# Reordering the batch-0 T product in the prologue: part-major passes on the tensor engine, with matching moves in the ACT and DVE programs

A Trainium2 kernel in raw Bass, reviewed for correctness before it was run.

## The reference

~~~python
import numpy as np
import jax
import jax.numpy as jnp
def _softmax(x, axis=-1):
    return jax.nn.softmax(x, axis=axis)
def _gelu(x):
    return jax.nn.gelu(x, approximate=True)
def _silu(x):
    return jax.nn.silu(x)
def _sigmoid(x):
    return jax.nn.sigmoid(x)
def _layernorm(x, axis=-1, eps=1e-05):
    m = jnp.mean(x, axis=axis, keepdims=True)
    v = jnp.var(x, axis=axis, keepdims=True)
    return (x - m) / jnp.sqrt(v + eps)
def _scatter_add(tgt, idx, src, axis=0):
    return tgt.at[idx].add(src)
def _segment_sum(src, seg, n):
    return jax.ops.segment_sum(src, seg, n)
kernel_name = 'mk_decoder_postln_d1_seqx_r2_c65682'
def setup_inputs(seed: int=0):
    np.random.seed(seed)
    _w = jnp.asarray
    def _rec_inputs():
        import jax
        import jax.numpy as jnp
        _rk = jax.random.key(seed)
        x = -0.0002928 + 1 * jax.random.normal(jax.random.fold_in(_rk, 1), (2, 2048, 512), jnp.float32)
        _lenS = 2048 - jax.random.randint(jax.random.fold_in(_rk, 7), (2,), 0, max(1, 2048 // 4) + 1, jnp.int32)
        _lenS2 = 154 - jax.random.randint(jax.random.fold_in(_rk, 8), (2,), 0, max(1, 154 // 4) + 1, jnp.int32)
        _ctx_1024P = jax.random.normal(jax.random.fold_in(_rk, 11), (2, 16, 512), jnp.float32)
        _ctx_1024c = jax.random.dirichlet(jax.random.fold_in(_rk, 511), 0.3 * jnp.ones((16,), jnp.float32), (2, 154))
        _ctx_1024t = jnp.einsum('bsk,bkd->bsd', _ctx_1024c, _ctx_1024P)
        _ctx_1024t = _ctx_1024t * jax.lax.rsqrt(jnp.mean(jnp.square(_ctx_1024t)) + 1e-12) * 0.953939
        ctx_1024 = -1.39393e-06 + 0.999914 * (_ctx_1024t + 0.3 * jax.random.normal(jax.random.fold_in(_rk, 611), (2, 154, 512), jnp.float32))
        _validS = jnp.arange(2048)[None, :] < _lenS[:, None]
        _validS2 = jnp.arange(154)[None, :] < _lenS2[:, None]
        _causal = jnp.tril(jnp.ones((2048, 2048), dtype=bool))
        mask_Bx1xSxS2_ik1 = jnp.where(jnp.broadcast_to(_validS2[:, None, None, :], (2, 1, 2048, 154)), 1, 0).astype(jnp.int32)
        return (x, ctx_1024, mask_Bx1xSxS2_ik1)
    x, ctx_1024, mask_Bx1xSxS2_ik1 = _rec_inputs()
    def _L0_attn_setup():
        import jax, jax.numpy as jnp
        import numpy as np
        B, N, D, H = (2, 1024, 512, 8)
        DH = D // H
        key = jax.random.key(seed)
        k0, k1, k2 = jax.random.split(key, 3)
        s = 1.0 / np.sqrt(D).astype(np.float32)
        return {'x': jax.random.normal(k0, (B, N, D), dtype=jnp.float32), 'w_qkv': jax.random.normal(k1, (3 * D, D), dtype=jnp.float32) * s, 'b_qkv': jnp.zeros((3 * D,), dtype=jnp.float32), 'w_o': jax.random.normal(k2, (D, D), dtype=jnp.float32) * s, 'b_o': jnp.zeros((D,), dtype=jnp.float32)}
    _L0_attn_all = _L0_attn_setup()
    _L0_attn_in = {k: v for k, v in _L0_attn_all.items() if k in ('w_qkv', 'b_qkv', 'w_o', 'b_o')}
    del _L0_attn_all
    def _L0_xattn_setup():
        import jax, jax.numpy as jnp
        import numpy as np
        D_MODEL = 512
        NUM_HEADS = 16
        D_K = D_MODEL // NUM_HEADS
        NEG_INF = -1000000000.0
        def _split_heads(x):
            B, S, _ = x.shape
            return x.reshape(B, S, NUM_HEADS, D_K).transpose(0, 2, 1, 3)
        key = jax.random.key(seed)
        ks = jax.random.split(key, 13)
        B, S = (2, 1024)
        scale = 1.0 / np.sqrt(D_MODEL)
        inp = {'Query': jax.random.normal(ks[0], (B, S, D_MODEL), jnp.float32), 'Key': jax.random.normal(ks[1], (B, S, D_MODEL), jnp.float32), 'Values': jax.random.normal(ks[2], (B, S, D_MODEL), jnp.float32), 'Mask': jax.random.randint(ks[3], (B, 1, S, S), 0, 2, jnp.int32), 'W_q': jax.random.normal(ks[4], (D_MODEL, D_MODEL), jnp.float32) * scale, 'b_q': jnp.zeros((D_MODEL,), jnp.float32), 'W_k': jax.random.normal(ks[5], (D_MODEL, D_MODEL), jnp.float32) * scale, 'b_k': jnp.zeros((D_MODEL,), jnp.float32), 'W_v': jax.random.normal(ks[6], (D_MODEL, D_MODEL), jnp.float32) * scale, 'b_v': jnp.zeros((D_MODEL,), jnp.float32), 'W_o': jax.random.normal(ks[7], (D_MODEL, D_MODEL), jnp.float32) * scale, 'b_o': jnp.zeros((D_MODEL,), jnp.float32)}
        return inp
    _L0_xattn_all = _L0_xattn_setup()
    _L0_xattn_in = {k: v for k, v in _L0_xattn_all.items() if k in ('W_q', 'b_q', 'W_k', 'b_k', 'W_v', 'b_v', 'W_o', 'b_o')}
    del _L0_xattn_all
    def _L0_ffn_setup():
        import jax, jax.numpy as jnp
        import numpy as np
        DIM = 512
        def _reference_tuple_inner(x, W_r, W_k, W_v, mu_r, mu_k):
            B, T, C = x.shape
            x_prev = jnp.concatenate([jnp.zeros((B, 1, C), x.dtype), x[:, :-1, :]], axis=1)
            xr = mu_r * x + (1.0 - mu_r) * x_prev
            xk = mu_k * x + (1.0 - mu_k) * x_prev
            r = jax.nn.sigmoid(jnp.einsum('btc,dc->btd', xr, W_r))
            k = jnp.einsum('btc,dc->btd', xk, W_k)
            k_act = jnp.square(jax.nn.relu(k))
            out = r * jnp.einsum('btc,dc->btd', k_act, W_v)
            new_state = x[:, -1, :]
            return (out, new_state)
        key = jax.random.key(seed)
        ks = jax.random.split(key, 6)
        B, T, C = (8, 1024, DIM)
        x = jax.random.normal(ks[0], (B, T, C), dtype=jnp.float32)
        s = 1.0 / np.sqrt(C)
        W_r = jax.random.uniform(ks[1], (C, C), jnp.float32, -s, s)
        W_k = jax.random.uniform(ks[2], (C, C), jnp.float32, -s, s)
        W_v = jax.random.uniform(ks[3], (C, C), jnp.float32, -s, s)
        mu_r = jax.random.uniform(ks[4], (C,), jnp.float32)
        mu_k = jax.random.uniform(ks[5], (C,), jnp.float32)
        return {'x': x, 'W_r': W_r, 'W_k': W_k, 'W_v': W_v, 'mu_r': mu_r, 'mu_k': mu_k}
    _L0_ffn_all = _L0_ffn_setup()
    _L0_ffn_in = {k: v for k, v in _L0_ffn_all.items() if k in ('W_r', 'W_k', 'W_v', 'mu_r', 'mu_k')}
    del _L0_ffn_all
    return {'x': x, 'ctx_1024': ctx_1024, 'mask_Bx1xSxS2_ik1': mask_Bx1xSxS2_ik1, 'L0_attn_w_qkv': _L0_attn_in['w_qkv'], 'L0_attn_b_qkv': _L0_attn_in['b_qkv'], 'L0_attn_w_o': _L0_attn_in['w_o'], 'L0_attn_b_o': _L0_attn_in['b_o'], 'L0_xattn_W_q': _L0_xattn_in['W_q'], 'L0_xattn_b_q': _L0_xattn_in['b_q'], 'L0_xattn_W_k': _L0_xattn_in['W_k'], 'L0_xattn_b_k': _L0_xattn_in['b_k'], 'L0_xattn_W_v': _L0_xattn_in['W_v'], 'L0_xattn_b_v': _L0_xattn_in['b_v'], 'L0_xattn_W_o': _L0_xattn_in['W_o'], 'L0_xattn_b_o': _L0_xattn_in['b_o'], 'L0_ffn_W_r': _L0_ffn_in['W_r'], 'L0_ffn_W_k': _L0_ffn_in['W_k'], 'L0_ffn_W_v': _L0_ffn_in['W_v'], 'L0_ffn_mu_r': _L0_ffn_in['mu_r'], 'L0_ffn_mu_k': _L0_ffn_in['mu_k']}
def reference(x, ctx_1024, mask_Bx1xSxS2_ik1, L0_attn_w_qkv, L0_attn_b_qkv, L0_attn_w_o, L0_attn_b_o, L0_xattn_W_q, L0_xattn_b_q, L0_xattn_W_k, L0_xattn_b_k, L0_xattn_W_v, L0_xattn_b_v, L0_xattn_W_o, L0_xattn_b_o, L0_ffn_W_r, L0_ffn_W_k, L0_ffn_W_v, L0_ffn_mu_r, L0_ffn_mu_k):
    import jax
    import jax.numpy as jnp
    def _L0_attn_ref(x, w_qkv, b_qkv, w_o, b_o):
        import jax, jax.numpy as jnp
        import numpy as np
        B, N, D, H = (2, 1024, 512, 8)
        DH = D // H
        b, n, d = x.shape
        h = H
        dh = d // h
        qkv = x @ w_qkv.T + b_qkv
        qkv = qkv.reshape(b, n, 3, dh, h)
        qkv = jnp.transpose(qkv, (2, 0, 4, 1, 3))
        q, k, v = (qkv[0], qkv[1], qkv[2])
        attn = jnp.einsum('bhik,bhjk->bhij', q, k)
        out = jnp.einsum('bhik,bhkj->bhij', attn, v)
        out = jnp.transpose(out, (0, 2, 1, 3)).reshape(b, n, d)
        return out @ w_o.T + b_o
    def _L0_xattn_ref(Query, Key, Values, Mask, W_q, b_q, W_k, b_k, W_v, b_v, W_o, b_o):
        import jax, jax.numpy as jnp
        import numpy as np
        D_MODEL = 512
        NUM_HEADS = 16
        D_K = D_MODEL // NUM_HEADS
        NEG_INF = -1000000000.0
        def _split_heads(x):
            B, S, _ = x.shape
            return x.reshape(B, S, NUM_HEADS, D_K).transpose(0, 2, 1, 3)
        q = _split_heads(Query @ W_q.T + b_q)
        k = _split_heads(Key @ W_k.T + b_k)
        v = _split_heads(Values @ W_v.T + b_v)
        scores = jnp.einsum('bhqd,bhkd->bhqk', q, k) / jnp.sqrt(jnp.float32(D_K))
        scores = jnp.where(Mask == 0, jnp.float32(NEG_INF), scores)
        attn = jax.nn.softmax(scores, axis=-1)
        out = jnp.einsum('bhqk,bhkd->bhqd', attn, v)
        B, H, S, Dk = out.shape
        out = out.transpose(0, 2, 1, 3).reshape(B, S, H * Dk)
        return out @ W_o.T + b_o
    def _L0_ffn_ref(x, W_r, W_k, W_v, mu_r, mu_k):
        import jax, jax.numpy as jnp
        import numpy as np
        DIM = 512
        def _reference_tuple_inner(x, W_r, W_k, W_v, mu_r, mu_k):
            B, T, C = x.shape
            x_prev = jnp.concatenate([jnp.zeros((B, 1, C), x.dtype), x[:, :-1, :]], axis=1)
            xr = mu_r * x + (1.0 - mu_r) * x_prev
            xk = mu_k * x + (1.0 - mu_k) * x_prev
            r = jax.nn.sigmoid(jnp.einsum('btc,dc->btd', xr, W_r))
            k = jnp.einsum('btc,dc->btd', xk, W_k)
            k_act = jnp.square(jax.nn.relu(k))
            out = r * jnp.einsum('btc,dc->btd', k_act, W_v)
            new_state = x[:, -1, :]
            return (out, new_state)
        return _reference_tuple_inner(x, W_r, W_k, W_v, mu_r, mu_k)[0]
    x = _layernorm(x + _L0_attn_ref(x, L0_attn_w_qkv, L0_attn_b_qkv, L0_attn_w_o, L0_attn_b_o), axis=-1)
    x = _layernorm(x + _L0_xattn_ref(x, ctx_1024, ctx_1024, mask_Bx1xSxS2_ik1, L0_xattn_W_q, L0_xattn_b_q, L0_xattn_W_k, L0_xattn_b_k, L0_xattn_W_v, L0_xattn_b_v, L0_xattn_W_o, L0_xattn_b_o), axis=-1)
    x = _layernorm(x + _L0_ffn_ref(x, L0_ffn_W_r, L0_ffn_W_k, L0_ffn_W_v, L0_ffn_mu_r, L0_ffn_mu_k), axis=-1)
    return x
_drawn_inputs = setup_inputs
def setup_inputs(seed=0):
    import zlib
    import numpy as np
    out = dict(_drawn_inputs(seed))
    spreads = {'L0_attn_b_qkv': (0.0, 0.1),
     'L0_attn_b_o': (0.0, 0.8),
     'L0_xattn_b_q': (0.0, 0.462),
     'L0_xattn_b_k': (0.0, 0.8),
     'L0_xattn_b_v': (0.0, 0.1),
     'L0_xattn_b_o': (0.0, 0.1)}
    factors = {'L0_ffn_W_r': 2.82, 'L0_ffn_mu_r': 6.838}
    for name, (base, spread) in spreads.items():
        noise = np.random.default_rng([zlib.crc32(name.encode()), seed]).standard_normal(out[name].shape)
        drawn = base * np.exp(spread * noise) if base else spread * noise
        out[name] = jnp.asarray(drawn.astype(out[name].dtype))
    for name, factor in factors.items():
        out[name] = (out[name] * factor).astype(out[name].dtype)
    return out
~~~

## The kernel before

This version passed the check below.

Parts that the change does not touch are left out, as marked.

~~~python
import numpy as np
import concourse.bass as bass
from concourse import mybir
from concourse.alu_op_type import AluOpType as ALU
F32 = mybir.dt.float32
F32R = mybir.dt.float32r
I32 = mybir.dt.int32
ACT = mybir.ActivationFunctionType
P = 128
B, S, D = 2, 2048, 512
KT = D // P
CTX = 154
HEADS, DK = 16, D // 16
HPG = P // DK
HG = HEADS // HPG
GK = HPG * CTX
SELF_DH = 64
GT = 256
TPG = GT // P
NG = B * S // GT
GPB = NG // B
RING = 4
V_TILES = -(-B * CTX // P)
UNITS = HG * TPG
EPS = 1e-5
SCALE = float(DK) ** -0.5
NEG = -float(2.0 ** 100)
HUGE = 3.0e38
WARM = 9
COLS = ("self_bq", "self_bv", "cross_bq", "cross_bk", "mu_r", "mu_k")
LATE_WEIGHTS = ("cross_wo", "ffn_wk", "ffn_wr", "ffn_wv")
ROWS = ("self_bk", "self_bv_row", "self_bo", "cross_bv", "cross_bo")
class Flag:
    def __init__(self, nc, ctx, name, per=1, step=1):
        self.sem, self.per, self.step = ctx.enter_context(nc.semaphore(name)), per, step
        self.up = (self.sem, step)
    def at(self, n, k=None):
        return self.sem, (n * self.per + (self.per if k is None else k)) * self.step
class Map:
    def __init__(self, nc):
# ... lines 41 to 59 left out
def f32(ap):
    return ap.bitcast(F32)
def three_pass(pe, out, sta, mov, first=True, last=True):
    pe.matmul(out, sta[0], mov[0], start=first, stop=False, skip_group_check=True)
    pe.matmul(out, sta[0], mov[1], start=False, stop=False, skip_group_check=True)
    return pe.matmul(out, sta[1], mov[0], start=False, stop=last, skip_group_check=True)
PAIRS = ((0, (0, 1)), (0, (2, 3)), (1, (1, 2)), (2, (2, 3)), (3, (1, 3)))
def head_blocks():
# ... lines 68 to 70 left out
def prologue(nc, io, mem, banks, weights, kv, m_in, xt, x_ring, place):
# ... lines 72 to 87 left out
    u0, u0_two, wq_two = f["u"][0], f["u_two"][0], f["wq_two"]
    g_two, self_wv_two = f["g_two"], f["wv_two"]
    gram = [banks[0:4], banks[4:8]]
    bk = col_sb[:, 3 * KT:4 * KT]
    rows_of = [(r, min(P, B * CTX - r)) for r in range(0, B * CTX, P)]
    TILES = B * S // P
    HALF = TILES // B
# ... lines 95 to 97 left out
    splits = {"self_wv": (f["self_wv"], *self_wv_two), **{name: weights[name] for name in early},
              "self_wq": (f["self_wq"], *wq_two)}
    place_of = list(splits).index
    t_bank, u_bank, m_bank = ([banks[i] for i in x] for x in ((3, 0, 1, 2), (1, 2, 3, 0), (1, 2, 3, 0)))
    s_bank = banks[2], banks[6]
    kv_bank, c_bank, t1_bank = banks[0], banks[7], banks[1]
# ... lines 104 to 119 left out
    with ExitStack() as ctx:
# ... lines 121 to 134 left out
        f_here["self_wq"] = f_here["self_bo"] = flag("self_wq_and_bo_here", 2, 16)
        w_high, w_low = flag("early_w_hi"), flag("early_w_lo")
        xt_here, xt_high, xt_low = flag("first_x_in", 1, 16), flag("first_x_hi"), flag("first_x_lo")
        g_dve, g_act, g_whole = flag("g_dve", KT // 2), flag("g_act", KT // 2 + KT), flag("g_whole", 2 * KT)
        s_mm, s_ok, mirror_mm = flag("s_mm"), flag("s_ok"), flag("mirror_mm")
        t_mm, t_ok, s_part_ok, c_part_ok = flag("t_mm", KT), flag("t_ok", KT), flag("s_part", 1 + KT), flag("c_part_and_u_low", 2 * KT)
        kv_mm, kv_ok, u_mm, u_ok = flag("kv_mm"), flag("kv_ok", 2 * KT), flag("u_mm", KT), flag("u_ok", 2 * KT)
        c_mm, c_ok = flag("c_mm"), flag("c_ok")
# ... lines 143 to 173 left out
        def act_program(act):
            def high(*tiles):
                for j in tiles:
                    act.wait_ge(*x_here[j % RING].at(j // RING))
# ... lines 178 to 181 left out
            def weight_high(name):
                raw, hi, _ = splits[name]
                act.wait_ge(*(w_here if name in early else f_here)[name].at(0))
                act.activation(hi[:], raw[:], ACT.Copy).then_inc(*w_high.up)
            def take_sums(b):
                act.wait_ge(*gram_mm.at((b + 1) * HALF - 1))
                for i in range(1, KT, 2):
                    act.activation(g[b][:, i, :], gram[b][i][:], ACT.Copy).then_inc(*g_act.up)
            def sums_high(b):
                for i in range(KT):
                    act.wait_ge(*g_whole.at(b, i + 1))
                    act.activation(g_two[b][0][:, i, :], g[b][:, i, :], ACT.Copy).then_inc(*g_act.up)
            def load_weight(name):
                act.dma_start(weights[name][0][:], wide(name)).then_inc(*w_here[name].up)
            def load_square(name):
                act.dma_start(f[name][:], wide(name)).then_inc(*f_here[name].up)
            def load_row(name):
                r = ("self_bk", "self_bv", "self_bo").index(name)
                act.dma_start(f[name][:], io["rows"][r:r + 1, :].broadcast_to([P, D])).then_inc(*f_here[name].up)
            def part_high(i):
                act.wait_ge(*part_in[i].at(0))
                act.activation(to_split[i][1], to_split[i][0], ACT.Copy).then_inc(*part_hi.up)
            high(0, 1, 2, 3, 4)
            part_high(0)
            high(5, 6, 7)
            for i in range(1, len(to_split)):
                part_high(i)
            load_square("self_wk")
            load_weight(early[0])
            high(8, 9, 10, 11)
            act.wait_ge(*biases_in.at(0))
            for m in range(KT):
                act.wait_ge(*k_mm.at(0, m + 1))
                act.activation(kt[:, m, :], gram[1][(m - 1) % KT][:, 0:B * CTX], ACT.Identity,
                               bias=bk[:, m:m + 1]).then_inc(*k_ok.up)
            load_square("self_wv")
            load_row("self_bv")
            high(12, 13)
            load_row("self_bk")
            high(14, 15, 16, 17)
            take_sums(0)
            load_weight(early[1])
            high(18, 19)
            load_square("self_wo")
            high(20, 21)
            load_square("self_wq")
            sums_high(0)
            weight_high("self_wv")
            high(22, 23)
            load_row("self_bo")
            high(24, 25)
            for i, name in enumerate((*early, "self_wq")):
                weight_high(name)
                high(2 * i + 26, 2 * i + 27)
            for q in range(KT):
                act.wait_ge(*u_mm.at(0, q + 1))
                act.activation(u0[:, q, :], u_bank[q][:], ACT.Copy).then_inc(*u_ok.up)
            for q in range(KT):
                act.wait_ge(*u_ok.at(0, q + 1))
                act.activation(u0_two[0][:, q, :], u0[:, q, :], ACT.Copy).then_inc(*u_ok.up)
            take_sums(1)
            act.wait_ge(*xt_here.at(0))
            act.activation(xt_hi[:], xt_in[:], ACT.Copy).then_inc(*xt_high.up)
            for i in range(KT):
                act.wait_ge(*m_mm.at(0, i + 1))
                act.activation(t[0][:, i, :], m_bank[i][:], ACT.Copy).then_inc(*m_out.up)
                if i == 0:
                    sums_high(1)
                act.wait_ge(*m_eye.at(0, i + 1))
                act.activation(m_hi[:, i, :], t[0][:, i, :], ACT.Copy).then_inc(*m_high.up)
        def dve_program(dve):
            def low(*tiles):
                for j in tiles:
                    i = j % RING
                    if j in vector_adds:
                        b = j // HALF
                        dve.wait_ge(*x_here[i].at(j // RING))
                        if j:
                            dve.wait_ge(*summed.at(j - 1))
                        else:
                            dve.wait_ge(*made.at(1))
                        dve.tensor_tensor(x_sum[:, b, :], x_sum[:, b, :], x_in[i][:], ALU.add).then_inc(*summed.up)
                    dve.wait_ge(*split_hi.at(j))
                    if j >= RING:
                        dve.wait_ge(*gram_mm.at(j - RING))
                    dve.tensor_tensor(by_k(x_lo[i]), by_k(x_in[i]), f32(x_hi[i]), ALU.subtract).then_inc(*split_lo.up)
            def weight_low(name):
                raw, hi, lo = splits[name]
                dve.wait_ge(*w_high.at(place_of(name)))
                dve.tensor_tensor(lo[:], raw[:], f32(hi[:]), ALU.subtract).then_inc(*w_low.up)
            def take_sums(b):
                dve.wait_ge(*gram_mm.at((b + 1) * HALF - 1))
                for i in range(0, KT, 2):
                    dve.tensor_copy(g[b][:, i, :], gram[b][i][:]).then_inc(*g_dve.up)
            def take_columns(b):
                dve.wait_ge(*s_mm.at(b))
                dve.tensor_copy(f["s_col"][:, b, :], s_bank[b][:, 0:KT]).then_inc(*s_ok.up)
            def take_mirror(b):
                dve.wait_ge(*mirror_mm.at(b))
                for i in range(KT):
                    dve.tensor_tensor(g[b][:, i, :], g[b][:, i, :], gram[b][i][:], ALU.add).then_inc(*g_whole.up)
            def sums_low(b, *parts):
                for i in parts:
                    dve.wait_ge(*g_act.at(b, KT // 2 + i + 1))
                    dve.tensor_tensor(g_two[b][1][:, i, :], g[b][:, i, :], f32(g_two[b][0][:, i, :]),
                                      ALU.subtract).then_inc(*g_whole.up)
            def take_t(*parts):
                for i in parts:
                    dve.wait_ge(*t_mm.at(0, i + 1))
                    dve.scalar_tensor_tensor(t[0][:, i, :], f["self_bv"][:], f["s_col"][:, 0, i:i + 1], t_bank[i][:],
                                             ALU.mult, ALU.add).then_inc(*t_ok.up)
            def part_low(i):
                raw, hi, lo = to_split[i]
                dve.wait_ge(*part_hi.at(0, i + 1))
                dve.tensor_tensor(lo, raw, f32(hi), ALU.subtract).then_inc(*part_lo.up)
            dve.memset(ones[:], 1.0).then_inc(*ones_set.up)
            low(0, 1, 2, 3, 4)
            part_low(0)
            low(5, 6, 7)
            for i in range(1, len(to_split)):
                part_low(i)
            low(8, 9)
            dve.wait_ge(*biases_in.at(0))
            for r, (r0, rn) in enumerate(rows_of):
                dve.wait_ge(*v_mm.at(0, r + 1))
                dve.tensor_tensor(v_raw[0:rn, r, :], gram[1][r][0:rn, :], bv_row[0:rn, :],
                                  ALU.add).then_inc(*v_sum.up)
            low(*range(10, 18))
            take_sums(0)
            low(18, 19)
            take_mirror(0)
            low(20, 21)
            sums_low(0, *range(KT))
            low(22, 23)
            take_columns(0)
            low(24, 25)
            weight_low("self_wv")
            low(26)
            dve.wait_ge(*f_here["self_wv"].at(0))
            dve.wait_ge(*f_here["self_bv"].at(0))
            dve.wait_ge(*s_ok.at(0))
            dve.tensor_scalar(s_part[:], f["self_bv"][:], float(S) / P, None, ALU.mult).then_inc(*s_part_ok.up)
            for k in range(KT):
                dve.wait_ge(*s_part_ok.at(0, k + 1))
                dve.scalar_tensor_tensor(s_part[:], f["self_wv"][:, k, :], f["s_col"][:, 0, k:k + 1], s_part[:],
                                         ALU.mult, ALU.add).then_inc(*s_part_ok.up)
            low(27)
            take_t(0, 1)
            weight_low("cross_wq")
            low(28, 29)
            weight_low("cross_wo")
            take_t(2, 3)
            weight_low("self_wq")
            low(30)
            dve.wait_ge(*kv_mm.at(0))
            for q, r, c in head_blocks():
                dve.tensor_copy(kv_t[0][r, q, r], kv_bank[r, c]).then_inc(*kv_ok.up)
            low(31)
            def c_times(q, at):
                dve.wait_ge(*u_ok.at(0, q + 1))
                if q == 0:
                    dve.tensor_scalar(c_part[:], u0[:, q, :], col_sb[:, q:q + 1], None, ALU.mult).then_inc(*c_part_ok.up)
                else:
                    dve.wait_ge(*c_part_ok.at(0, at))
                    dve.scalar_tensor_tensor(c_part[:], u0[:, q, :], col_sb[:, q:q + 1], c_part[:],
                                             ALU.mult, ALU.add).then_inc(*c_part_ok.up)
            dve.wait_ge(*biases_in.at(0))
            c_times(0, 0)
            c_times(1, 1)
            for q in range(KT):
                dve.wait_ge(*u_ok.at(0, KT + q + 1))
                dve.tensor_tensor(u0_two[1][:, q, :], u0[:, q, :], f32(u0_two[0][:, q, :]), ALU.subtract).then_inc(
                    *c_part_ok.up)
            c_times(2, 2)
            c_times(3, 3 + KT)
            take_sums(1)
            take_mirror(1)
            def add_one(i):
                dve.wait_ge(*m_out.at(0, i + 1))
                dve.tensor_tensor(t[0][:, i, i * P:(i + 1) * P], t[0][:, i, i * P:(i + 1) * P], ident[:],
                                  ALU.add).then_inc(*m_eye.up)
            def take_m(i):
                dve.wait_ge(*m_high.at(0, i + 1))
                dve.tensor_tensor(m_lo[:, i, :], t[0][:, i, :], f32(m_hi[:, i, :]), ALU.subtract).then_inc(*m_low.up)
            add_one(0)
            dve.wait_ge(*xt_high.at(0))
            dve.tensor_tensor(xt_lo[:], xt_in[:], f32(xt_hi[:]), ALU.subtract).then_inc(*xt_low.up)
            take_m(0)
            add_one(1)
            sums_low(1, 0, 1)
            take_m(1)
            sums_low(1, 2, 3)
            add_one(2)
            take_columns(1)
# ... lines 376 to 394 left out
            for b in range(B):
                m = pool.memset(kv_t[b][:], 0.0)
            m.then_inc(*zeroed.up)
            for j in range(len(vector_adds), TILES):
                add(j)
        def pe_program(pe):
            def sums(*tiles):
                for j in tiles:
                    b, i = j // HALF, j % RING
                    pe.wait_ge(*split_lo.at(j))
                    if j == HALF:
                        pe.wait_ge(*k_ok.at(0))
                    pe.wait_ge(*halved.at(j))
                    for r in range(KT):
                        sta = x_hi[i][:, r, :]
                        pe.matmul(gram[b][r][:], sta, x_lo[i][:], start=(j % HALF == 0), stop=False, skip_group_check=True)
                        for row, (c0, c1) in PAIRS:
                            if row == r:
                                p0, p1 = (2 * c + (c != r) for c in (c0, c1))
                                m = pe.matmul(by_k(gram[b][r])[:, c0:c1 + 1:c1 - c0, :], sta,
                                              x_blocks[i][:, p0:p1 + 1:p1 - p0, :], start=False,
                                              stop=((j + 1) % HALF == 0), skip_group_check=True)
                    m.then_inc(*gram_mm.up)
            def mirror(b):
                pe.wait_ge(*g_dve.at(b))
                pe.wait_ge(*g_act.at(b, KT // 2))
                for i in range(KT):
                    for j in range(KT):
                        m = pe.transpose(gram[b][i][:, j * P:(j + 1) * P], g[b][:, j, i * P:(i + 1) * P], ident[:])
                m.then_inc(*mirror_mm.up)
            def columns(b):
                pe.wait_ge(*g_whole.at(b, KT))
                pe.wait_ge(*summed.at((b + 1) * HALF - 1))
                for k in range(KT):
                    m = pe.matmul(s_bank[b][:, k:k + 1], x_sum[:, b, k * P:(k + 1) * P], ones[:, 0:1], start=True, stop=True)
                m.then_inc(*s_mm.up)
            def t_product(*parts):
                for i in parts:
                    if i == 0:
                        for g_part, w_part in ((0, 0), (1, 0), (0, 1)):
                            if w_part:
                                pe.wait_ge(*w_low.at(place_of("self_wv")))
                            for k in range(KT):
                                m = pe.matmul(t_bank[i][:], g_two[0][g_part][:, k, 0:P], self_wv_two[w_part][:, k, :],
                                              start=(g_part + w_part + k == 0), stop=(w_part == 1 and k == KT - 1))
                    else:
                        for k in range(KT):
                            m = three_pass(pe, t_bank[i][:], [x[:, k, i * P:(i + 1) * P] for x in g_two[0]],
                                           [x[:, k, :] for x in self_wv_two], first=(k == 0), last=(k == KT - 1))
                    m.then_inc(*t_mm.up)
            def m_product(i):
                for q in range(KT):
                    m = three_pass(pe, m_bank[i][:], [x[:, q, i * P:(i + 1) * P] for x in wq_two],
                                   [x[:, q, :] for x in u0_two], first=(q == 0), last=(q == KT - 1))
                m.then_inc(*m_mm.up)
            pe.wait_ge(*ones_set.at(0))
            for i in range(WARM):
                pe.matmul(gram[1][i % KT][:, 0:P], ones[:], ones[:], start=True, stop=True)
            sums(*range(2 * RING))
            pe.wait_ge(*part_lo.at(0, 3))
            for r, (r0, rn) in enumerate(rows_of):
                for k in range(KT):
                    m = three_pass(pe, gram[1][r][0:rn, :], [x[:, k, r0:r0 + rn] for x in ctx_two],
                                   [x[:, k, :] for x in wv_two], first=(k == 0), last=(k == KT - 1))
                m.then_inc(*v_mm.up)
            pe.wait_ge(*part_lo.at(0))
            for m4 in range(KT):
                if m4:
                    pe.wait_ge(*v_sum.at(0, m4))
                for k in range(KT):
                    m = three_pass(pe, gram[1][(m4 - 1) % KT][:, 0:B * CTX], [x[:, k, m4 * P:(m4 + 1) * P] for x in wk_two],
                                   [x[:, k, :] for x in ctx_two], first=(k == 0), last=(k == KT - 1))
                m.then_inc(*k_mm.up)
            sums(*range(2 * RING, HALF + 2))
            pe.wait_ge(*zeroed.at(0))
            mirror(0)
            sums(18, 19)
            columns(0)
            sums(20, 21, 22, 23, 24, 25)
            pe.wait_ge(*w_high.at(place_of("self_wv")))
            pe.wait_ge(*g_whole.at(0))
            pe.wait_ge(*s_ok.at(0))
            t_product(0, 1, 2, 3)
            sums(26)
            pe.wait_ge(*t_ok.at(0))
            pe.wait_ge(*s_part_ok.at(0))
            pe.wait_ge(*f_here["self_wk"].at(0))
            pe.wait_ge(*f_here["self_bk"].at(0))
            for q in range(KT):
                cols = slice(q * P, (q + 1) * P)
                for k in range(KT):
                    pe.matmul(kv_bank[:, cols], t[0][:, k, cols], f["self_wk"][:, k, cols], start=(k == 0), stop=False)
                m = pe.matmul(kv_bank[:, cols], s_part[:, cols], f["self_bk"][:, cols], start=False, stop=True)
            m.then_inc(*kv_mm.up)
            sums(27, 28)
            pe.wait_ge(*kv_ok.at(0))
            pe.wait_ge(*f_here["self_wo"].at(0))
            for q in range(KT):
                pe.matmul(u_bank[q][:], kv_t[0][:, q, :], f["self_wo"][:, q, :], start=True, stop=True).then_inc(*u_mm.up)
            sums(29, 30, 31)
            pe.wait_ge(*u_ok.at(0))
            pe.wait_ge(*c_part_ok.at(0, 2 + KT))
            pe.wait_ge(*w_low.at(place_of("self_wq")))
            m_product(0)
            mirror(1)
            m_product(1)
            m_product(2)
            columns(1)
            pe.wait_ge(*c_part_ok.at(0))
            pe.matmul(c_bank[:], ones[:], c_part[:], start=True, stop=True).then_inc(*c_mm.up)
            m_product(3)
            pe.wait_ge(*m_out.at(0, 1))
            pe.wait_ge(*g_whole.at(1))
            for k in range(KT):
                three_pass(pe, t1_bank[:], [x[:, k, 0:P] for x in g_two[1]], [x[:, k, :] for x in self_wv_two],
                           first=(k == 0), last=(k == KT - 1))
        with nc.Block():
            sp_program(nc.sync)
            act_program(nc.scalar)
            dve_program(nc.vector)
# ... lines 515 to 539 left out
def layers(nc, io, mem, tile, psum, weights, kv, m_in, xt, park, fold, out):
    from contextlib import ExitStack
    kt, v_first, v_rest, c_row, bo_row = kv
    col_sb = io["col_sb"]
    g1_two, t1, kv_t1, u1 = (fold[x][1] for x in ("g_two", "t", "kv_t", "u"))
    u1_two, wq_two, wv_two = fold["u_two"][1], fold["wq_two"], fold["wv_two"]
    s_col, s_part, c_part = (fold[x] for x in ("s_col", "s_part", "c_part"))
# ... lines 547 to 553 left out
    bq = col_sb[:, 2 * KT:3 * KT]
    s_bank, t_bank, rv_bank = psum[0:3]
    d0, d1 = (x[:] for x in psum[3:5])
    LAST = NG - 1
# ... lines 558 to 562 left out
    with ExitStack() as ctx:
# ... lines 564 to 574 left out
        row_min, row_sum, row_inv = (mem.place(x, [P, 2, TPG, HPG]) for x in ("row_min", "row_sum", "row_inv"))
        two = {"y": (d1, d0), "x1": (d1, d0), "q": (d0, d1), "o": (d1, d0), "x2": (t_bank, t_bank), "k": (d0, d1), "r": (d1, d0),
               "v": (d0, d1)}
        free = [s_bank[:, i, :] for i in range(HPG)]
        last = {("o", LAST): (d0, d1), ("x2", LAST - 1): (d1, d0), ("r", LAST - 2): (d0, d1), ("r", LAST - 1): free[0:2],
                ("r", LAST): free[0:2], ("x2", LAST): free[2:4]}
        bank = lambda kind, n, i: last.get((kind, n), two[kind])[i]
        m_bank = (d0, d0, d1, d0)
        t1_bank = [*(s_bank[:, i, :] for i in range(1, KT)), rv_bank[:]]
# ... lines 584 to 602 left out
        s_mm = flag("s_mm", HG)
        s_min, p_exp, p_inv, p_norm, t_mm, t_out = (
            flag(x, UNITS) for x in ("s_min", "p_exp", "p_inv", "p_norm", "t_mm", "t_out"))
        rest_mm, rest_out, pv_mm, ot_hi_ok, ot_lo_ok = (
            flag(x, HG) for x in ("rest_mm", "rest_out", "pv_mm", "ot_hi", "ot_lo"))
# ... lines 608 to 612 left out
        out_kept = flag("out_kept", 1, 16)
        parts = ((0, slice(0, D), free[2]), (1, slice(0, D // 2), free[3]), (1, slice(D // 2, D), d0))
        end_mm, end_gated, end_sum, end_stat = (flag(x, len(parts)) for x in ("end_mm", "end_gated", "end_sum", "end_stat"))
        end_mom, end_var, end_rstd, end_ok = (flag(x, TPG) for x in ("end_mom", "end_var", "end_rstd", "end_ok"))
        end_kept = flag("end_kept", TPG, 16)
        def sp_program(sp):
# ... lines 619 to 637 left out
            def load_weight(name):
# ... lines 639 to 641 left out
                sp.dma_start(raw[name][:], io[name].rearrange("(k p) n -> p k n", p=P)).then_inc(*w_here.up)
            def park(*parts):
                i, j = parts[0], parts[-1] + 1
                sp.wait_ge(*fm_eye.at(0, j))
                sp.dma_start(m_park.rearrange("p (k n) -> p k n", k=KT)[:, i:j, :], t1[:, i:j, :]).then_inc(*m_parked.up)
# ... lines 647 to 649 left out
            for n in range(-1, NG + 3):
                a, e = n + 1, n - 2
                if n == 1:
                    sp.wait_ge(*fc_ok.at(0))
                    sp.dma_start(c_park, fold["c_row"][:]).then_inc(*c_parked.up)
                if live(e - 1) and e - 1 < LAST:
                    store(e - 1)
                if live(a) and a % GPB == GPB - 1 and a + 1 < NG:
                    load_batch(batch(a) + 1)
                if live(a + 1):
# ... lines 660 to 675 left out
        def act_program(act):
            def weight_high(name):
                act.wait_ge(*w_here.at(late.index(name)))
                act.activation(w[name][0][:], raw[name][:], ACT.Copy).then_inc(*w_hi_ok.up)
            def take_u(*parts):
                for k in parts:
                    act.wait_ge(*fu_mm.at(0, k + 1))
                    act.activation(u1[:, k, :], (d1, d0)[k % 2][:], ACT.Copy).then_inc(*fu_ok.up)
# ... lines 684 to 715 left out
            def take_turned(n, g, t):
                act.wait_ge(*t_mm.at(n, g * TPG + t + 1))
                if n + g:
                    act.wait_ge(*pv_mm.at(n, g))
                act.activation(pt[:, 0:HPG, t * P:(t + 1) * P], t_bank[:].rearrange("p (c n) -> p c n", c=HPG),
                               ACT.Copy).then_inc(*t_out.up)
            def take_rest(n, g):
# ... lines 723 to 755 left out
            for n in range(-1, LAST):
# ... lines 757 to 790 left out
                elif n == 1:
# ... lines 792 to 803 left out
                    exponentials(n, 3, 1)
                else:
                    if live(n):
                        exponentials(n, 2, 0)
# ... lines 808 to 916 left out
        def dve_program(dve):
            def weight_low(name):
                dve.wait_ge(*w_hi_ok.at(late.index(name)))
                dve.tensor_tensor(w[name][1][:], raw[name][:], f32(w[name][0][:]), ALU.subtract).then_inc(*w_lo_ok.up)
            def take_t(*parts):
                for i in parts:
                    if i:
                        dve.wait_ge(*ft_mm.at(0, i))
# ... lines 925 to 933 left out
            def take_kv():
                dve.wait_ge(*fkv_mm.at(0))
                for k, r, c in head_blocks():
                    dve.tensor_copy(kv_t1[r, k, r], d0[r, c]).then_inc(*fkv_ok.up)
            def bias_u(*parts):
                for k in parts:
                    dve.wait_ge(*fu_ok.at(0, k + 1))
                    if k == 0:
                        dve.tensor_scalar(c_part[:], u1[:, k, :], col_sb[:, k:k + 1], None, ALU.mult).then_inc(*fc_part.up)
                    else:
                        dve.wait_ge(*fc_part.at(0, k))
                        dve.scalar_tensor_tensor(c_part[:], u1[:, k, :], col_sb[:, k:k + 1], c_part[:],
# ... lines 946 to 952 left out
            def take_c():
                dve.wait_ge(*fc_mm.at(0))
                dve.tensor_tensor(fold["c_row"][:], d1[:], fold["self_bo"][:], ALU.add).then_inc(*fc_ok.up)
            def add_one(*parts):
                for i in parts:
                    cols = slice(i * P, (i + 1) * P)
                    dve.wait_ge(*fm_out.at(0, i + 1))
                    dve.tensor_tensor(t1[:, i, cols], t1[:, i, cols], ident[:], ALU.add).then_inc(*fm_eye.up)
            def next_m_low(*parts):
                for k in parts:
                    dve.wait_ge(*m_hi_ok.at(0, k + 1))
                    dve.tensor_tensor(m_lo[:, k, :], m_raw[:, k, :], f32(m_hi[:, k, :]), ALU.subtract).then_inc(*m_lo_ok.up)
# ... lines 965 to 983 left out
            def y_finish(n, t):
                rows = x1[n % 2]
                dve.wait_ge(*y_mm.at(n, t + 1))
                if n == GPB and t == 0:
                    dve.wait_ge(*c_here.at(0))
                dve.tensor_tensor(rows[:, t, :], bank("y", n, t)[:], c_row[:], ALU.add).then_inc(*y_sum.up)
# ... lines 990 to 1019 left out
            def carry(n):
                first, last = x2t[:, :, 0:1], x2t[:, :, GT:GT + 1]
                if n:
                    for g in "rk":
                        dve.wait_ge(*mix_ok[g].at(n - 1))
                if n % GPB == 0:
                    dve.memset(first, 0.0).then_inc(*carried.up)
                else:
                    dve.tensor_copy(first, last).then_inc(*carried.up)
            def difference(n):
                dve.wait_ge(*x2t_out.at(n))
                dve.wait_ge(*carried.at(n))
                dve.tensor_tensor(diff[:], x2t[:, :, 1:1 + GT], x2t[:, :, 0:GT], ALU.subtract).then_inc(*diff_ok.up)
            def blend(n, g):
                c0 = {"k": 5 * KT, "r": 4 * KT}[g]
                dve.wait_ge(*diff_ok.at(n))
                if n == 0 and g == "r":
                    dve.wait_ge(*c_parked.at(0))
                elif n:
# ... lines 1039 to 1067 left out
            def end_finish(i):
                t, cols, to = parts[i]
                st, mo, var, _ = norm[3]
                dve.wait_ge(*r_out.at(LAST, t + 1))
# ... lines 1072 to 1081 left out
                if i != 1:
                    dve.wait_ge(*end_stat.at(0, i + 1))
                    dve.bn_aggr(mo[:, t, :], st[:, 0, :] if t == 0 else st[:].rearrange("p t s -> p (t s)")).then_inc(
                        *end_mom.up)
                    dve.wait_ge(*end_mom.at(0, t + 1))
# ... lines 1087 to 1093 left out
            sum_weights(0)
            take_t(0)
            dve.wait_ge(*setup.at(0))
            for n in range(-1, LAST):
# ... lines 1098 to 1128 left out
                if n == 2:
                    weight_low("ffn_wr")
                if live(f):
                    normalise(2, f, x2[f % 2])
# ... lines 1133 to 1143 left out
                if n == -1:
                    take_t(1)
                if a:
                    make_mask(a)
                if n == 1:
                    add_one(0, 1, 2)
                if n == 2:
                    weight_low("ffn_wv")
                x1t_low(a, 0)
                if n < 2:
# ... lines 1154 to 1160 left out
                if n == -1:
                    make_mask(0)
                    take_t(2)
                    weight_low("ffn_wk")
                    sum_weights(1)
                if live(f):
# ... lines 1167 to 1176 left out
                if live(e):
                    k_low(e, 1)
                if live(f) and n > 1:
                    k_mix_low(f)
                if live(n):
# ... lines 1182 to 1186 left out
                if n == -1:
                    take_t(3)
                if n == 0:
                    take_c()
# ... lines 1191 to 1238 left out
            for h in range(2):
                k_square(LAST, h)
                k_low(LAST, h)
            for i in range(len(parts)):
                end_finish(i)
            for t in range(TPG):
# ... lines 1245 to 1331 left out
        def pe_program(pe):
            def row_product(to, sta, mov, t):
                cols = slice(t * P, (t + 1) * P)
                for k in range(KT):
                    m = three_pass(pe, to[:], (sta[0][:, k, cols], sta[1][:, k, cols]),
                                   (mov[0][:, k, :], mov[1][:, k, :]), first=(k == 0), last=(k == KT - 1))
                return m
            def column_product(to, weight, mov, h):
                for i in range(2):
                    cols = slice((2 * h + i) * P, (2 * h + i + 1) * P)
                    for k in range(KT):
                        m = three_pass(pe, to[:, i * GT:(i + 1) * GT], (weight[0][:, k, cols], weight[1][:, k, cols]),
                                       (mov[0][:, k, :], mov[1][:, k, :]), first=(k == 0), last=(k == KT - 1))
                return m
            def turn(to, rows, t):
                for k in range(KT):
                    m = pe.transpose(to[:, k * P:(k + 1) * P], rows[:, t, k * P:(k + 1) * P], ident[:])
                return m
            def fold_t(*parts):
                for i in parts:
                    for k in range(KT):
                        m = three_pass(pe, t1_bank[i], [x[:, k, i * P:(i + 1) * P] for x in g1_two],
                                       [x[:, k, :] for x in wv_two], first=(k == 0), last=(k == KT - 1))
                    m.then_inc(*ft_mm.up)
            def fold_kv():
# ... lines 1357 to 1364 left out
                m.then_inc(*fkv_mm.up)
            def fold_u(*parts):
                for c in parts:
                    if c < 2:
                        pe.wait_ge(*y_sum.at(1, 1 + c))
                    else:
                        pe.wait_ge(*fu_ok.at(0, c - 1))
                    pe.matmul((d1, d0)[c % 2][:], kv_t1[:, c, :], fold["self_wo"][:, c, :],
# ... lines 1373 to 1377 left out
            def fold_m(i):
# ... lines 1379 to 1383 left out
                elif i == 2:
                    pe.wait_ge(*y_sum.at(2, 1))
                else:
                    pe.wait_ge(*q_out.at(2, 1))
                if i == 0:
                    for w_part, u_part in ((0, 0), (1, 0), (0, 1)):
                        if u_part:
                            pe.wait_ge(*fc_part.at(0))
# ... lines 1392 to 1440 left out
            def transposes(n, g, t):
# ... lines 1442 to 1447 left out
                for h in range(HPG):
                    m = pe.transpose(t_bank[:, h * P:(h + 1) * P], prob[g % 2][:, t, h * CTX:h * CTX + P], ident[:])
                m.then_inc(*t_mm.up)
                if t == TPG - 1:
                    if n + g:
# ... lines 1453 to 1484 left out
            def x2_turn(n, t):
# ... lines 1486 to 1492 left out
                elif t == 0:
                    pe.wait_ge(*t_out.at(n + 1, 2 * TPG if n else 2 * TPG - 1))
                else:
                    pe.wait_ge(*x2t_out.at(n, 1))
# ... lines 1497 to 1692 left out
def decoder_layer(nc, whole, io, out):
    from contextlib import ExitStack
    m_park = nc.dram_tensor("m_scratch", (P, KT * D), F32, kind="Internal").ap()
    c_park = nc.dram_tensor("c_scratch", (P, D), F32, kind="Internal").ap()
# ... lines 1697 to 1718 left out
    KB = 1024
# ... lines 1720 to 1746 left out
    with ExitStack() as ctx:
        psum = [ctx.enter_context(nc.psum_tensor(name, shape, F32)) for name, shape in
# ... lines 1749 to 1753 left out
def kernel(**inputs):
# ... lines 1755 to 1780 left out
    io = {n: nc.dram_tensor(n, v.shape, mybir.dt.from_np(v.dtype), kind="ExternalInput").ap() for n, v in arrays.items()}
    out = nc.dram_tensor("out", (B * S, D), F32, kind="ExternalOutput").ap()
# ... lines 1783 to 1787 left out
~~~

## The change

The change starts the batch-0 product T = G·Wv earlier, right after tile 22 of the Gram sums instead of after tile 25. `t_product` now runs all four output blocks with the high parts first, then the low part of G, then the low part of the weight, so the tensor engine can work while DVE still produces those low parts. ACT splits `self_wv` one tile later, after `high(22)`. DVE takes its low parts, the columns and all four T blocks in an order that matches the new demand.

~~~diff
--- before.py
+++ after.py
@@ -225,10 +225,11 @@
             load_square("self_wo")
             high(20, 21)
             load_square("self_wq")
             sums_high(0)
+            high(22)
             weight_high("self_wv")
-            high(22, 23)
+            high(23)
             load_row("self_bo")
             high(24, 25)
             for i, name in enumerate((*early, "self_wq")):
                 weight_high(name)
@@ -310,34 +311,30 @@
             take_sums(0)
             low(18, 19)
             take_mirror(0)
             low(20, 21)
+            low(22)
             sums_low(0, *range(KT))
-            low(22, 23)
+            weight_low("self_wv")
             take_columns(0)
-            low(24, 25)
-            weight_low("self_wv")
-            low(26)
+            low(23, 24, 25, 26)
             dve.wait_ge(*f_here["self_wv"].at(0))
             dve.wait_ge(*f_here["self_bv"].at(0))
             dve.wait_ge(*s_ok.at(0))
             dve.tensor_scalar(s_part[:], f["self_bv"][:], float(S) / P, None, ALU.mult).then_inc(*s_part_ok.up)
             for k in range(KT):
                 dve.wait_ge(*s_part_ok.at(0, k + 1))
                 dve.scalar_tensor_tensor(s_part[:], f["self_wv"][:, k, :], f["s_col"][:, 0, k:k + 1], s_part[:],
                                          ALU.mult, ALU.add).then_inc(*s_part_ok.up)
-            low(27)
-            take_t(0, 1)
+            take_t(0, 1, 2, 3)
+            low(27, 28)
             weight_low("cross_wq")
-            low(28, 29)
             weight_low("cross_wo")
-            take_t(2, 3)
-            weight_low("self_wq")
-            low(30)
             dve.wait_ge(*kv_mm.at(0))
             for q, r, c in head_blocks():
                 dve.tensor_copy(kv_t[0][r, q, r], kv_bank[r, c]).then_inc(*kv_ok.up)
-            low(31)
+            low(29, 30, 31)
+            weight_low("self_wq")
             def c_times(q, at):
                 dve.wait_ge(*u_ok.at(0, q + 1))
                 if q == 0:
                     dve.tensor_scalar(c_part[:], u0[:, q, :], col_sb[:, q:q + 1], None, ALU.mult).then_inc(*c_part_ok.up)
@@ -427,22 +424,21 @@
                 pe.wait_ge(*summed.at((b + 1) * HALF - 1))
                 for k in range(KT):
                     m = pe.matmul(s_bank[b][:, k:k + 1], x_sum[:, b, k * P:(k + 1) * P], ones[:, 0:1], start=True, stop=True)
                 m.then_inc(*s_mm.up)
-            def t_product(*parts):
-                for i in parts:
-                    if i == 0:
-                        for g_part, w_part in ((0, 0), (1, 0), (0, 1)):
-                            if w_part:
-                                pe.wait_ge(*w_low.at(place_of("self_wv")))
-                            for k in range(KT):
-                                m = pe.matmul(t_bank[i][:], g_two[0][g_part][:, k, 0:P], self_wv_two[w_part][:, k, :],
-                                              start=(g_part + w_part + k == 0), stop=(w_part == 1 and k == KT - 1))
-                    else:
+            def t_product():
+                for g_part, w_part in ((0, 0), (1, 0), (0, 1)):
+                    if g_part:
+                        pe.wait_ge(*g_whole.at(0))
+                    if w_part:
+                        pe.wait_ge(*w_low.at(place_of("self_wv")))
+                    for i in range(KT):
                         for k in range(KT):
-                            m = three_pass(pe, t_bank[i][:], [x[:, k, i * P:(i + 1) * P] for x in g_two[0]],
-                                           [x[:, k, :] for x in self_wv_two], first=(k == 0), last=(k == KT - 1))
-                    m.then_inc(*t_mm.up)
+                            m = pe.matmul(t_bank[i][:], g_two[0][g_part][:, k, i * P:(i + 1) * P],
+                                          self_wv_two[w_part][:, k, :], start=(g_part + w_part + k == 0),
+                                          stop=(w_part == 1 and k == KT - 1))
+                        if w_part:
+                            m.then_inc(*t_mm.up)
             def m_product(i):
                 for q in range(KT):
                     m = three_pass(pe, m_bank[i][:], [x[:, q, i * P:(i + 1) * P] for x in wq_two],
                                    [x[:, q, :] for x in u0_two], first=(q == 0), last=(q == KT - 1))
@@ -469,14 +465,13 @@
             pe.wait_ge(*zeroed.at(0))
             mirror(0)
             sums(18, 19)
             columns(0)
-            sums(20, 21, 22, 23, 24, 25)
+            sums(20, 21, 22)
             pe.wait_ge(*w_high.at(place_of("self_wv")))
-            pe.wait_ge(*g_whole.at(0))
-            pe.wait_ge(*s_ok.at(0))
-            t_product(0, 1, 2, 3)
-            sums(26)
+            pe.wait_ge(*g_act.at(0, KT // 2 + KT))
+            t_product()
+            sums(23, 24, 25, 26)
             pe.wait_ge(*t_ok.at(0))
             pe.wait_ge(*s_part_ok.at(0))
             pe.wait_ge(*f_here["self_wk"].at(0))
             pe.wait_ge(*f_here["self_bk"].at(0))
~~~

## The check

The check is the build for the chip, then a run in the instruction-level simulator with its race detector on. The run must end, and the outputs must be finite and agree with the reference within bounds. The ways it can end:

A. it passes
B. a data race: two accesses to the same memory (SBUF, PSUM or DRAM) that nothing orders, a PSUM bank conflict among them
C. a semaphore race: a wait that different increments can meet, or an increment or clear that is not ordered with a wait and can change what the wait sees
D. deadlock or hang: instructions wait on each other for ever, whether the build finds the cycle, the simulator stops, or the run times out
E. NaN or inf turns up in an output or on the way
F. wrong values: finite, but they differ from the reference by more than the check allows
G. a read of memory that was never written or still holds another tile's data, or an access out of bounds
H. the build refuses the kernel: no space, an operand or instruction that the hardware rules do not allow, or a check of the builder such as low-precision accumulation
I. the chip stops the program with an error

## The review, before the run

**Bank map.** `t_bank` takes banks (3, 0, 1, 2), `s_bank = banks[2], banks[6]`, `kv_bank = banks[0]`, and `gram[0]` is `banks[0:4]`. So `t_bank[3]` and `s_bank[0]` are the same bank, bank 2.

**Least trusted place: bank 2 between `columns(0)` and `t_product`.**
- `columns(0)` writes `s_bank[0][:, 0:4]` and raises `s_mm`.
- DVE's `take_columns(0)` reads those columns into `f["s_col"]` and raises `s_ok`.
- The old code had `pe.wait_ge(*s_ok.at(0))` before `t_product`. The change deletes that wait.

What PE now waits on before it first writes bank 2 (i = 3 of the high·high pass, `start=True` at k = 0):
- `split_lo.at(22)`, raised by DVE's `low(22)`, which precedes `take_columns(0)` in DVE order.
- `w_high` for `self_wv`, raised by ACT.
- `g_act.at(0, 6)`, raised by ACT's `sums_high(0)`. That depends only on the mirror adds.

None of these follows `take_columns(0)`. The two waits inside `t_product` do not help either. `g_whole.at(0)` comes from `sums_low`, and `w_low` from `weight_low("self_wv")`; both precede `take_columns(0)` on DVE, and both guard passes after the first write of bank 2. The `s_ok` wait that remains is on DVE.

The timing is close. After `w_high`, DVE runs `weight_low` over 2048 fp32 elements, about 2.3 µs by the skill's VectorE tensor_tensor formula, and only then the column copy. PE has 12 matmuls of 512 columns before bank 2, roughly 2.6 µs if each takes one warm pass. Whoever wins, no semaphore orders the read and the write. If PE wins, `s_col` holds partial T values and corrupts `s_part` and `take_t`. The Trainium skill's PSUM page also makes a PE write beside a VectorE read in one bank and quadrant a collision. The race detector should report this pair.

**Other banks.** Banks 3, 0 and 1 are last read by `take_mirror(0)`. `columns(0)` waits `g_whole.at(0, KT)` first, so those are ordered. `kv_bank` reuses bank 0 after `t_ok.at(0)`, and `u_bank` follows through `kv_ok`. Gram tiles 16–31 use banks 4–7 and do not meet T.

**Operands.** The first pass needs G high (`g_act` count 6 = 2 + 4) and Wv high, both waited for. G low has `g_whole.at(0)` = 8, and Wv low has `w_low`. All are covered.

**Counts.** `t_mm` rises once per block in the last pass, four in total, and `take_t` waits for 1 to 4. `w_low` rises in the order self_wv, cross_wq, cross_wo, self_wq, matching `place_of`. ACT raises `w_high` in that same order.

**Accumulation.** `start` is true only at the first k of the first pass, and `stop` only at the last k of the last pass. The four groups are open at once, but in four different banks. The three products per block are the same as before, so numerics hold.

**Deadlock.**
- `low(22)` needs `high(22)`, after `sums_high(0)`, which needs only `take_mirror(0)`.
- `low(26)` needs `gram_mm.at(22)`, raised before `t_product`.
- `t_product` does not depend on tiles 23–26 or on `take_t`.
- `low(27, 28)` needs tiles 23 and 24, which PE sums before it waits for `t_ok`.
- `low(31)` needs tile 27, summed before PE's `kv_ok` wait, and `kv_ok` is raised before `low(29, 30, 31)`.
- `weight_low("self_wq")` after `low(31)` still precedes the waiter, `m_product(0)`.

No cycle was found.

**Shapes, space.** No allocation changes. The slices `i * P:(i + 1) * P` are those the old code used.

Chances: A 4, B 89, C 1, D 2, E 0.5, F 2.5, G 0.5, H 0.5, I 0.
Forecast: B

## The result

The version failed with a data race.

~~~text
PsumBankConflict: PSUM bank conflict (core 0): PE WRITE(scores) and the earlier DVE READ(scores) both use PSUM bank 2, partitions 0-31, and nothing orders them: the earlier instruction is DVE instruction #63 and engine PE is only synchronized with DVE instructions through #57. Two engines may not access one 2048-byte PSUM bank within the same 32-partition quadrant at the same time, reads included and whether or not their bytes overlap (here partitions 0-127 on DVE and 0-127 on PE): the bank is one single-ported RAM per partition and the hardware does not arbitrate. On trn2 the NEFF runs to completion and NRT reports TRAINIUM_NC_ERROR_TYPE_PSUM_COLLISION (NRT_EXEC_COMPLETED_WITH_ERR, code 1004), a colliding read can return corrupted data and a colliding Activation or DVE write is mostly dropped; measured for every pairing of a PE write, an Activation read or write and a DVE read or write in one block, clean across quadrants and across banks. Order the two with a semaphore wait, or put them on different banks. (neuron-cc's scheduler fences such pairs, in a pass concourse does not run; Tile serializes the accesses to each PSUM bank.)
Prior Instruction I-673 : DVE TensorCopy wait:S[s_mm]>=1 out=[dt.float32@s_col_52_set:[[8, 128], [1, 4]]] in=[dt.float32@scores_set+1024:[[2048, 128], [1, 4]]]  update:S[s_ok]++1
Current Instruction I-1234 :  PE Matmult out=[dt.float32@scores_set+1024:[[2048, 128], [1, 512]]] in=[dt.float32r@self_wv_hi_132_set:[[2048, 128], [1, 512]], dt.float32r@g0_hi_128_set+384:[[2048, 128], [1, 128]]] start_tensor_calc=True stop_tensor_calc=False tile_size=(128, 128) tile_position=(0, 0) 
~~~

## The repair

A later version passed the same check. Against the failing version:

~~~diff
--- before.py
+++ after.py
@@ -306,22 +306,22 @@
             for r, (r0, rn) in enumerate(rows_of):
                 dve.wait_ge(*v_mm.at(0, r + 1))
                 dve.tensor_tensor(v_raw[0:rn, r, :], gram[1][r][0:rn, :], bv_row[0:rn, :],
                                   ALU.add).then_inc(*v_sum.up)
             low(*range(10, 18))
             take_sums(0)
             low(18, 19)
             take_mirror(0)
             low(20, 21)
+            take_columns(0)
             low(22)
             sums_low(0, *range(KT))
             weight_low("self_wv")
-            take_columns(0)
             low(23, 24, 25, 26)
             dve.wait_ge(*f_here["self_wv"].at(0))
             dve.wait_ge(*f_here["self_bv"].at(0))
             dve.wait_ge(*s_ok.at(0))
             dve.tensor_scalar(s_part[:], f["self_bv"][:], float(S) / P, None, ALU.mult).then_inc(*s_part_ok.up)
             for k in range(KT):
                 dve.wait_ge(*s_part_ok.at(0, k + 1))
                 dve.scalar_tensor_tensor(s_part[:], f["self_wv"][:, k, :], f["s_col"][:, 0, k:k + 1], s_part[:],
                                          ALU.mult, ALU.add).then_inc(*s_part_ok.up)
@@ -463,18 +463,19 @@
                 m.then_inc(*k_mm.up)
             sums(*range(2 * RING, HALF + 2))
             pe.wait_ge(*zeroed.at(0))
             mirror(0)
             sums(18, 19)
             columns(0)
             sums(20, 21, 22)
             pe.wait_ge(*w_high.at(place_of("self_wv")))
             pe.wait_ge(*g_act.at(0, KT // 2 + KT))
+            pe.wait_ge(*s_ok.at(0))
             t_product()
             sums(23, 24, 25, 26)
             pe.wait_ge(*t_ok.at(0))
             pe.wait_ge(*s_part_ok.at(0))
             pe.wait_ge(*f_here["self_wk"].at(0))
             pe.wait_ge(*f_here["self_bk"].at(0))
             for q in range(KT):
                 cols = slice(q * P, (q + 1) * P)
                 for k in range(KT):
~~~

## Which parts matter

Each of these was run through the same check:

- only the part of the repair at lines 315 to 315 (from `low(22)`) of the failing version: failed with a data race ("RaceCondition: Single-core race (core 0) / WRITE(s_col_52) without proper synchronization with prior op WRITE(s_col_52) which is DVE instruction #57, but this WRITE is only synchronized with DVE instructions through #54. / Prior Instruction I-660 : DVE TensorCopy wait:S[s_mm]>=1 out=[dt.float32@s_col_52_set:[[8, 128], [1, 4]]] in=[dt.float32@scores_set+1024:[[2048, 128], [1, 4]]]  update:S[s_ok]++1")
- only the part of the repair at lines 318 to 318 (from `take_columns(0)`) of the failing version: deadlocked ("DeadlockException: Deadlock detected! / simulate(): machine quiescent with 14 timeline(s) still parked — deadlock: /   core 0 I-1316: parked on SemWait { wait: SyncWait { sync_type: semaphore, id: 144, ant_name: Some("t_ok"), wait_mode: sem_ge_imm, wait_value: Some(4), wait_reg: None }, receive_overhead_ns: 12 }")
- only the part of the repair at lines 472 to 472 (from `t_product()`) of the failing version: passed the check

## Why

**The lines.** `t_bank` takes banks (3, 0, 1, 2) and `s_bank = banks[2], banks[6]`, so `t_bank[3]` and `s_bank[0]` are the same bank. `columns(0)` puts the column sums there. On DVE, `take_columns(0)` copies them to `f["s_col"]` and raises `s_ok`. PE then overwrites the bank in `t_product`. The change removed three things that ordered this read before that write.

- It deleted `pe.wait_ge(*s_ok.at(0))` ahead of `t_product`.
- It reordered the tiles. Before, DVE ran `take_columns(0)` and then `low(24, 25)`, and PE ran `sums(20, 21, 22, 23, 24, 25)` before `t_product`. PE therefore also waited for `split_lo` increments that come after the copy on DVE. Now PE stops at tile 22, and `take_columns(0)` comes after `low(22)`.
- It made `t_product` part-major and moved `weight_low("self_wv")` ahead of `take_columns(0)`. Before, PE passed the `w_low` wait in block 0, ahead of block 3 in bank 2, and DVE raised that increment after the copy.

**The arithmetic of the message.** The PE operands name the instruction. `g0_hi` is at offset 384 = 3 · 128, so i = 3 and k = 0. `self_wv_hi` is at offset 0, and `start_tensor_calc=True`. This is the thirteenth matmul of the high·high pass, and its output at element 1024 = 2 · 512 is bank 2.

The DVE operand is the `TensorCopy` of four columns from the same address. The gap between #57 and #63 fits the DVE code. The subtract of `low(22)` would be #57, the four of `sums_low` #58 to #61, `weight_low("self_wv")` #62, and `take_columns(0)` #63. PE's latest DVE knowledge at that point is `split_lo` of tile 22. Its `w_high` and `g_act` waits reach ACT, whose `sums_high(0)` rests only on earlier DVE work. The waits on `g_whole` and `w_low` inside `t_product` come after the first pass over all four banks.

**The repair.** The added `pe.wait_ge(*s_ok.at(0))` passed the check alone, so it is sufficient. It is a real cure: the copy itself raises `s_ok` on completion, and PE cannot start `t_product` before that. It closes no cycle, because nothing ahead of `take_columns(0)` on DVE waits for `t_product`.

The other two pieces are one move of `take_columns(0)` to before `low(22)`. Each half alone fails for a reason of its own.

- The insertion alone runs the copy twice, and the second write of `s_col` races with the first. The message reports #57 against #54.
- The deletion alone leaves no `take_columns(0)`. In DVE order, `dve.wait_ge(*s_ok.at(0))` stands before `take_t(0, 1, 2, 3)`, and the only other raiser of `s_ok` in the printed code, `take_columns(1)`, stands further down. In PE order, `pe.wait_ge(*t_ok.at(0))` stands after `t_product` and `sums(23, 24, 25, 26)`. DVE waits for an increment that it could only make later itself, `take_t` never runs, and the wait for `t_ok` at 4 stays parked. The DVE half of this is read from the code; the message prints only the `t_ok` wait.

The whole move is not needed to pass. Its evident use is timing: with the wait alone, PE stands behind `sums_low` and `weight_low("self_wv")`.

**Not settled.** The move of both halves without the wait was not run. By DVE order it would put the copy ahead of the `split_lo` increment that PE does wait for. No run shows the speed of either form. The message calls the DVE read the earlier access, but no values were compared, so whether this run's numbers were wrong is unknown.

## On a chip

Yes, it can do harm. The tool message and the Trainium skill's PSUM page say that a PE write beside a VectorE read in one bank and quadrant raises `PSUM_COLLISION`, with status 1004, and can return wrong data to the reader. By the code, if PE got ahead of the copy altogether, `s_col` would hold partial T values; no chip run is shown.

## The review in hindsight

The review named the fault and the letter. The deciding step was matching `t_bank[3]` with `s_bank[0]` and then asking, for each wait that PE still makes before its first write of bank 2, which DVE instruction stands behind it. Its answer, `split_lo.at(22)`, fits the tool's limit at #57, and its place, "i = 3 of the high·high pass, `start=True` at k = 0", is the matmul in the message.

It also rightly set aside `g_whole` and `w_low` on two counts: both come before `take_columns(0)` on DVE, and both guard later passes.

One side estimate was loose. "After `w_high`, DVE runs `weight_low`" leaves out `low(22)` and the four `sums_low` subtracts, which stand ahead of it on DVE and start only once ACT has done `high(22)`. The 2.6 µs for PE uses rates the skill gives for bf16, while the message shows float32r operands. Nothing rested on it, since the review concluded that no semaphore orders the pair whoever wins.

It could have added that the old code had two more protections, the tile order through `low(24, 25)` and `sums(20, 21, 22, 23, 24, 25)`, and the `w_low` wait in block 0 of `t_product`, both of which the change also removed.

## What to carry to other kernels

When a wait is deleted because the data it names are not operands of the next instructions, check whether it also frees a PSUM bank that those instructions write. List every name that maps to each bank. When work is moved earlier on one engine, recount which instruction of the other engine its remaining waits reach, since an order that held through a later tile's semaphore can vanish with the move. A wait on the increment raised by the last reader itself was enough here.
